# A change to a kernel

A Trainium2 kernel in raw Bass. Each change is traced through the code before it is run; then its result is given, and at the end why.

## The inputs

From the reference program:

~~~python
kernel_name = 'mk_flamingo_gated_d1_seqx_r4_1289a8'
~~~

The reference program's inputs, by name, type and shape:

~~~text
x: float32 [32, 128, 256]
ctx_1024: float32 [32, 128, 256]
g_xattn: float32 [1]
g_ffn: float32 [1]
L0_xattn_w: float32 [1, 1, 256]
L0_xattn_u: float32 [1, 1, 256]
L0_ffn_clip_x: float32 [1]
L0_ffn_clip_down: float32 [1]
L0_ffn_w_gate: float32 [704, 256]
L0_ffn_w_up: float32 [704, 256]
L0_ffn_w_down: float32 [256, 704]
~~~

## The kernel

This version passes the check below.

~~~python
from contextlib import ExitStack
import concourse.bass as bass
from concourse import mybir
ALU = mybir.AluOpType
ACT = mybir.ActivationFunctionType
AX = mybir.AxisListType
F32 = mybir.dt.float32
BF16 = mybir.dt.bfloat16
I8 = mybir.dt.int8
P = 128
QMAX = 127.0
EPS = 1e-5
def wait(engine, semaphore, value):
    if isinstance(value, int) and value <= 0:
        return
    engine.wait_ge(semaphore, value)
def gated_rwkv_ffn(nc, x, ctx_kv, g_xattn, g_ffn, w, u, clip_x, clip_down, w_gate, w_up, w_down, out):
    SEQS, T, C = x.shape
    I = w_gate.shape[0]
    CH = C // P
    GS = 4
    GROUPS = SEQS // GS
    UNIT = GS * T
    GC = GS * C
    TOK = SEQS * T
    KI = I // P
    IR = I - KI * P
    KA = KI + 1
    BT = 1024
    BLOCKS = TOK // BT
    HB = KI * BT + BT // 2
    CK = 8
    CHUNKS = C // CK
    PAIRS = CHUNKS // 2
    CG = C // P
    LAGS = 2 * T - 1
    SLOTS = 6
    BANKS = 6
    HALF = CK * SEQS
    assert T == P and IR == P // 2 and UNIT == 512 and CH == 2 and 2 * HALF == 512 and CG == 2
    with ExitStack() as stack:
        def sb(name, shape, dt=F32):
            return stack.enter_context(nc.sbuf_tensor(name, shape, dt))
        def sem(name):
            return stack.enter_context(nc.semaphore(name))
        x_all = sb("x_all", [P, SEQS * C])
        z_t = sb("z_t", [P, CH, TOK])
        xq = sb("xq", [P, 2, 2, CH, 512], BF16)
        wgT = sb("wgT", [P, CH, KA * P], BF16)
        wuT = sb("wuT", [P, CH, KA * P], BF16)
        wdT = sb("wdT", [P, KA, C], BF16)
        w_scale = sb("w_scale", [P, 2, KA])
        ident = sb("ident", [P, P])
        ident_b = sb("ident_b", [P, P], BF16)
        ones = sb("ones", [P, P])
        flip = sb("flip", [P, P])
        small = sb("small", [P, 64])
        peaks = sb("peaks", [P, GROUPS])
        h_peaks = sb("h_peaks", [P, BLOCKS * KA])
        down_row = sb("down_row", [P, 2, C])
        silu_out = sb("silu_out", [P, 2, BT])
        up_out = sb("up_out", [P, BT])
        hidden = sb("hidden", [P, BLOCKS * HB])
        x8 = sb("x8", [P, 2, CH, 512], I8)
        h8_space = sb("h8_space", [P, 2 * HB // 4])
        WC = KA * C
        w_int = sb("w_int", [P, WC], I8)
        w_intb = sb("w_intb", [P, WC], BF16)
        ekp = hidden[:, 0:2 * SEQS * C]
        ek, pk = [ekp.rearrange("p (c q b) -> p q c b", q=2, b=SEQS)[:, q, :, :] for q in range(2)]
        at = 2 * SEQS * C
        ring = [hidden[:, at + i * GC:at + (i + 1) * GC] for i in range(SLOTS)]
        assert at + SLOTS * GC <= BLOCKS * HB and CK * T == GC
        def lag_tile(j):
            return ring[(GROUPS + j) % SLOTS].rearrange("p (g t) -> p g t", t=T)
        z_all = hidden[:, 0:SEQS * C]
        z_flat = z_t[:, :, :].rearrange("p h n -> p (h n)")
        ez = z_flat.rearrange("p (c b) -> p c b", b=SEQS)
        late = silu_out[:, :, :].rearrange("p s n -> p (s n)")
        den = h8_space[:, WC:WC + 2 * 512].rearrange("p (s n) -> p s n", s=2)
        rden = late[:, 0:2 * 512].rearrange("p (s n) -> p s n", s=2)
        mixed = late[:, 2 * 512:4 * 512].rearrange("p (s c b) -> p s c b", s=2, b=SEQS)
        lnd = up_out[:, 0:512]
        lag_w = late[:, 0:CG * LAGS].rearrange("p (i j) -> p i j", i=CG)
        lag_row = down_row[:, :, :].rearrange("p j c -> p (j c)")[:, 0:LAGS]
        xq_flat = xq[:, :, :, :, :].rearrange("p a b c d -> p (a b c d)").bitcast(F32)
        w_nat = [xq_flat[:, 0:WC], h8_space[:, 0:WC], xq_flat[:, 0:WC]]
        hq = z_flat[:, 0:HB].bitcast(BF16).rearrange("p (s n) -> p s n", s=2)
        ffn = [tile.rearrange("p (s n) -> p s n", s=4) for tile in (z_flat[:, HB:HB + 4 * 512], late)]
        h8 = h8_space[:, :].bitcast(I8).rearrange("p (s n) -> p s n", s=2)
        silu_even = [silu_out[:, 0, :], h8_space[:, 0:BT]]
        up_even = [up_out[:, :], h8_space[:, BT:2 * BT]]
        lag_dram = nc.dram_tensor("lag_w", [P, CG * LAGS], F32, kind="Internal")
        ps = stack.enter_context(nc.psum_tensor("ps", [P, 8, 512], F32))
        TURN = 6
        def z_bank(g):
            return (2, 6, 0)[g % 3]
        def pieces(b):
            return [(k, k + 1) for k in range(KA)] if b == 0 else [(0, KA // 2), (KA // 2, KA)]
        def piece(b, k):
            before = 0 if b == 0 else KA + 2 * (b - 1)
            return before + (k + 1 if b == 0 else 1 + k // (KA // 2))
        EVEN = (KA + 1) // 2
        ODD = KA // 2
        SUMS = TOK // (2 * T)
        dve_sums = [n for n in range(SUMS) if n >= SUMS - 8 and n % 4 >= 2]
        pool_sums = [n for n in range(SUMS) if n not in dve_sums]
        def turned(g):
            return ps[:, 2 * (g % 3):2 * (g % 3) + 2, :].rearrange("p a n -> p (a n)")
        def group(tile, g):
            return tile[:, :, g * GS:(g + 1) * GS]
        names = ["g_x", "g_f", "clx", "cld", "tanh_x", "tanh_f", "sgx", "sgd", "s_x", "inv_x", "s_h", "inv_h",
                 "top", "out_scale"]
        S = {n: small[:, i:i + 1] for i, n in enumerate(names)}
        wu = small[:, 16:16 + 2 * CG]
        down_scale = small[:, 24:26]
        down_inv = small[:, 26:28]
        top_all = small[:, 28:29]
        w_inv = sb("w_inv", [P, 2, KA])
        down_diag = sb("down_diag", [P, CH, P])
        mix_scale = sb("mix_scale", [P, 2, KA])
        bn1 = sb("bn1", [P, GS, 6])
        mv1 = sb("mv1", [P, SEQS, 2])
        ve1 = sb("ve1", [P, GS])
        rs1 = sb("rs1", [P, GS])
        nr1 = sb("nr1", [P, SEQS])
        mr1 = sb("mr1", [P, SEQS])
        bn2 = sb("bn2", [P, SEQS, 2, 6])
        mv2 = sb("mv2", [P, SEQS, 2])
        ve2 = sb("ve2", [P, GS])
        rs2 = sb("rs2", [P, SEQS])
        nr2 = sb("nr2", [P, SEQS])
        mr2 = sb("mr2", [P, SEQS])
        consts = sb("consts", [P, 3, GS])
        s = {n: sem(n) for n in (
            "gate_in", "up_in", "down_in", "g_x_in", "g_f_in", "clx_in", "cld_in", "w_in", "u_in",
            "ones_set", "ident_set", "flip_set", "lags_set", "lag_done", "lag_stored",
            "tanh_done", "clips_done", "prep",
            "w_rec", "w_quant", "w_cast", "w_turned", "w_stored",
            "ctx_back", "ek_done", "pk_done", "ab_done", "den_done", "ln_done", "rden_done", "mix_done", "x1_done",
            "bn1_done", "mv1_done", "ve1_done", "rs1_done", "sc1_done", "ez_done",
            "bn2_done", "mv2_done", "ve2_done", "rs2_done", "sc2_done", "z_done", "zT", "z_kept", "peak_done",
            "top_done", "topT",
            "scale_x", "x8_done", "xq_done", "gate_done", "up_done", "silu_done", "up_kept", "h_even", "h_odd",
            "hpeak_done", "h_top_done", "h_topT", "row_ps",
            "h8_done", "hq_done", "down_done", "ffn_done", "sum_done", "dve_sum_done", "out_done")}
        x_in = [sem(f"x_in{g}") for g in range(GROUPS)]
        ring_in = [sem(f"ring_in{i}") for i in range(SLOTS)]
        weights_in = s["gate_in"], s["up_in"], s["down_in"]
        block = stack.enter_context(nc.Block())
        x_v = x.rearrange("b t c -> t b c")
        ctx_v = ctx_kv.rearrange("b t c -> t b c")
        out_v = out.rearrange("b t c -> t b c")
        def seqs(tile, first, n):
            return tile[:, first * C:(first + n) * C].rearrange("p (b c) -> p b c", c=C)
        def half_bank(j, q):
            return ps[:, j % BANKS, :].rearrange("p (c q b) -> p q c b", q=2, b=SEQS)[:, q, :, :]
        @block.sync
        def _(sp):
            def load_values(name, src):
                sp.dma_start(S[name], src.rearrange("(a b) -> a b", a=1).broadcast_to([P, 1])) \
                    .then_inc(s[name + "_in"], 16)
            def load_ctx(g):
                if g >= SLOTS:
                    sp.wait_ge(s["ctx_back"], g - SLOTS + 1)
                sp.dma_start(ring[g % SLOTS].rearrange("p (b c) -> p b c", c=C),
                             ctx_v[:, g * GS:(g + 1) * GS, :]).then_inc(ring_in[g % SLOTS], 16)
            def load_x(g):
                sp.dma_start(seqs(x_all, g * GS, GS), x_v[:, g * GS:(g + 1) * GS, :]).then_inc(x_in[g], 16)
            def load_lags(j):
                before = GROUPS + j - SLOTS
                if before < GROUPS:
                    sp.wait_ge(s["ctx_back"], before + 1)
                else:
                    sp.wait_ge(s["ab_done"], before - GROUPS + 1)
                src = bass.AP(lag_dram, j * CK * LAGS, [[1, P], [LAGS, CK], [1, T]])
                sp.dma_start(lag_tile(j), src).then_inc(ring_in[(GROUPS + j) % SLOTS], 16)
            def load_weights(m):
                if m < 2:
                    src = (w_gate, w_up)[m]
                    rows = w_nat[m].rearrange("p (k c) -> p k c", c=C)
                    sp.dma_start(rows[:, 0:KI, :],
                                 src[0:KI * P, :].rearrange("(k p) c -> p k c", p=P)).then_inc(weights_in[m], 16)
                    for half in range(2):
                        sp.dma_start(rows[half * IR:(half + 1) * IR, KI, :],
                                     src[KI * P:I, :]).then_inc(weights_in[m], 16)
                else:
                    down, src = w_nat[m].rearrange("p (h i) -> p h i", h=CH), w_down.rearrange("(h p) i -> p h i", p=P)
                    sp.wait_ge(s["w_quant"], 1)
                    sp.dma_start(down[:, :, 0:I], src).then_inc(weights_in[m], 16)
                    sp.dma_start(down[:, :, I:KA * P], src[:, :, KI * P:I]).then_inc(weights_in[m], 16)
            with nc.allow_non_contiguous_dma("256 values, once"):
                sp.dma_start(wu[:, 0:CG], w.rearrange("a b (p i) -> p (a b i)", i=CG)).then_inc(s["w_in"], 16)
                sp.dma_start(wu[:, CG:2 * CG], u.rearrange("a b (p i) -> p (a b i)", i=CG)).then_inc(s["u_in"], 16)
            load_values("g_x", g_xattn)
            for g in range(GROUPS):
                load_x(g)
            for g in range(GROUPS):
                load_ctx(g)
            sp.wait_ge(s["lag_stored"], 16)
            for j in range(CHUNKS):
                load_lags(j)
                if j == 5:
                    load_weights(0)
                if j == 9:
                    load_weights(1)
                if j == 14:
                    load_weights(2)
                if j == 20:
                    load_values("g_f", g_ffn)
                    load_values("clx", clip_x)
                    load_values("cld", clip_down)
            for n in range(SUMS):
                if n in dve_sums:
                    sp.wait_ge(s["dve_sum_done"], dve_sums.index(n) + 1)
                else:
                    sp.wait_ge(s["sum_done"], pool_sums.index(n) + 1)
                sp.dma_start(out_v[:, 2 * n:2 * n + 2, :], seqs(x_all, 2 * n, 2)).then_inc(s["out_done"], 16)
            sp.wait_ge(s["out_done"], 16 * SUMS)
        @block.gpsimd
        def _(pool):
            nc.gpsimd.iota(lag_row[:, 0:T], [[-1, T]], base=T - 2, channel_multiplier=0,
                           allow_small_or_imprecise_dtypes=True).then_inc(s["lags_set"], 1)
            nc.gpsimd.iota(lag_row[:, T:LAGS], [[1, T - 1]], base=0, channel_multiplier=0,
                           allow_small_or_imprecise_dtypes=True).then_inc(s["lags_set"], 1)
            nc.gpsimd.memset(ones[:, :], 1.0).then_inc(s["ones_set"], 1)
            for i, value in enumerate((-0.5, EPS, -1.0)):
                nc.gpsimd.memset(consts[:, i, :], value).then_inc(s["ones_set"], 1)
            pool.wait_ge(s["ones_set"], 4)
            nc.gpsimd.affine_select(out=ident[:, :], in_=ones[:, :], compare_op=ALU.is_equal, fill=0.0, base=0,
                                    pattern=[[-1, P]], channel_multiplier=1).then_inc(s["ident_set"], 1)
            pool.wait_ge(s["ident_set"], 1)
            nc.gpsimd.tensor_copy(ident_b[:, :], ident[:, :]).then_inc(s["ident_set"], 1)
            pool.wait_ge(s["ident_set"], 2)
            nc.gpsimd.affine_select(out=flip[:, :], in_=ones[:, :], compare_op=ALU.is_equal, fill=0.0, base=1 - P,
                                    pattern=[[1, P]], channel_multiplier=1).then_inc(s["flip_set"], 1)
            def rstd1(g):
                pool.wait_ge(s["mv1_done"], g + 1)
                mean, var = mv1[:, g * GS:(g + 1) * GS, 0], mv1[:, g * GS:(g + 1) * GS, 1]
                nr, mr = nr1[:, g * GS:(g + 1) * GS], mr1[:, g * GS:(g + 1) * GS]
                nc.gpsimd.tensor_tensor(ve1[:, :], var, consts[:, 1, :], ALU.add).then_inc(s["ve1_done"], 1)
                pool.wait_ge(s["ve1_done"], g + 1)
                nc.gpsimd.tensor_tensor(rs1[:, :], ve1[:, :], consts[:, 0, :], ALU.pow).then_inc(s["rs1_done"], 1)
                pool.wait_ge(s["rs1_done"], g + 1)
                nc.gpsimd.tensor_tensor(nr, rs1[:, :], consts[:, 2, :], ALU.mult)
                nc.gpsimd.tensor_tensor(mr, rs1[:, :], mean, ALU.mult).then_inc(s["sc1_done"], 1)
            def rstd2(g):
                pool.wait_ge(s["mv2_done"], g + 1)
                mean, var = mv2[:, g * GS:(g + 1) * GS, 0], mv2[:, g * GS:(g + 1) * GS, 1]
                rs, nr, mr = [t[:, g * GS:(g + 1) * GS] for t in (rs2, nr2, mr2)]
                nc.gpsimd.tensor_tensor(ve2[:, :], var, consts[:, 1, :], ALU.add).then_inc(s["ve2_done"], 1)
                pool.wait_ge(s["ve2_done"], g + 1)
                nc.gpsimd.tensor_tensor(rs, ve2[:, :], consts[:, 0, :], ALU.pow).then_inc(s["rs2_done"], 1)
                pool.wait_ge(s["rs2_done"], 2 * g + 1)
                nc.gpsimd.tensor_tensor(nr, rs, consts[:, 2, :], ALU.mult).then_inc(s["rs2_done"], 1)
                pool.wait_ge(s["rs2_done"], 2 * g + 2)
                nc.gpsimd.tensor_tensor(mr, nr, mean, ALU.mult).then_inc(s["sc2_done"], 1)
            def residual(m):
                pool.wait_ge(s["mix_done"], 2 * m + 2)
                xs = x_all[:, :].rearrange("p (b c) -> p b c", c=C)[:, :, 2 * m * CK:2 * (m + 1) * CK]
                nc.gpsimd.tensor_tensor(xs, xs, mixed[:, m % 2, :, :].rearrange("p c b -> p b c"),
                                        ALU.add).then_inc(s["x1_done"], 1)
            for g in range(GROUPS):
                rstd1(g)
            for m in range(PAIRS):
                residual(m)
            for g in range(GROUPS):
                rstd2(g)
            with pool.Fori(0, BLOCKS // 2) as pair:
                b = 2 * pair
                for i in range(2 * EVEN):
                    half, k = i // EVEN, 2 * (i % EVEN)
                    pool.wait_ge(s["silu_done"], KA * (b + half) + k + 3)
                    pool.wait_ge(s["up_kept"], EVEN * (b + 1) + i + 1)
                    nc.gpsimd.tensor_tensor(hidden[:, bass.ds((b + half) * HB + k * BT, BT)], silu_even[i % 2],
                                            up_even[i % 2], ALU.mult).then_inc(s["h_even"], 1)
            for n in pool_sums:
                pool.wait_ge(s["ffn_done"], n + 1)
                xs = x_all[:, n * 2 * C:(n + 1) * 2 * C]
                nc.gpsimd.tensor_tensor(xs, xs, ffn[n // 4 % 2][:, n % 4, :], ALU.add).then_inc(s["sum_done"], 1)
        @block.scalar
        def _(act):
            act.wait_ge(s["g_x_in"], 16)
            nc.scalar.activation(S["tanh_x"], S["g_x"], ACT.Tanh).then_inc(s["tanh_done"], 1)
            nc.scalar.preload_act_table_set("natural_log_exp_and_others")
            def lag_weights():
                act.wait_ge(s["lags_set"], 2)
                act.wait_ge(s["w_in"], 16)
                for i in range(CG):
                    nc.scalar.activation(lag_w[:, i, :], lag_row, ACT.Exp, scale=wu[:, i:i + 1]) \
                        .then_inc(s["lag_done"], 1)
                act.wait_ge(s["u_in"], 16)
                act.wait_ge(s["lag_done"], CG)
                nc.scalar.activation(lag_w[:, :, T - 1], wu[:, CG:2 * CG], ACT.Exp).then_inc(s["lag_done"], 1)
                act.wait_ge(s["lag_done"], CG + 1)
                act.dma_start(lag_dram[:, :], lag_w.rearrange("p i j -> p (i j)")).then_inc(s["lag_stored"], 16)
            def exp_k(g):
                act.wait_ge(s["ctx_back"], g + 1)
                nc.scalar.activation(group(ek, g), turned(g).rearrange("p (b c) -> p c b", c=C), ACT.Exp).then_inc(s["ek_done"], 1)
            def exp_z(g):
                act.wait_ge(s["sc1_done"], g + 1)
                xs = seqs(x_all[:, :], g * GS, GS)
                for i in range(GS):
                    n = g * GS + i
                    last = nc.scalar.activation(ez[:, :, n], xs[:, i, :], ACT.Exp,
                                                scale=nr1[:, n:n + 1], bias=mr1[:, n:n + 1])
                last.then_inc(s["ez_done"], 1)
            def reciprocal(m):
                act.wait_ge(s["den_done"], 2 * m + 2)
                wait(act, s["rden_done"], m)
                nc.scalar.activation(lnd, den[:, m % 2, :], ACT.Ln).then_inc(s["ln_done"], 1)
                act.wait_ge(s["ln_done"], m + 1)
                wait(act, s["mix_done"], 2 * m - 2)
                nc.scalar.activation(rden[:, m % 2, :], lnd, ACT.Exp, scale=-1.0).then_inc(s["rden_done"], 1)
            def normalise(g):
                act.wait_ge(s["sc2_done"], g + 1)
                xs = seqs(x_all[:, :], g * GS, GS)
                for i in range(GS):
                    n = g * GS + i
                    last = nc.scalar.activation(z_all[:, n * C:(n + 1) * C], xs[:, i, :], ACT.Identity,
                                                scale=rs2[:, n:n + 1], bias=mr2[:, n:n + 1])
                last.then_inc(s["z_done"], 1)
            def keep_z(g):
                act.wait_ge(s["zT"], g + 1)
                nc.scalar.activation(z_t[:, :, g * UNIT:(g + 1) * UNIT], ps[:, z_bank(g):z_bank(g) + 2, :],
                                     ACT.Copy).then_inc(s["z_kept"], 1)
            def quantise_weights(m):
                act.wait_ge(s["w_rec"], m + 1)
                cols, parts, inverse = (C, KA, w_inv[:, m, :]) if m < 2 else (KA * P, CH, down_inv)
                for i in range(parts):
                    last = nc.scalar.activation(w_int[:, i * cols:(i + 1) * cols], w_nat[m][:, i * cols:(i + 1) * cols],
                                                ACT.Copy, scale=inverse[:, i:i + 1])
                last.then_inc(s["w_quant"], 1)
            def cast_weights(m):
                act.wait_ge(s["w_quant"], m + 1)
                wait(act, s["w_turned"], m)
                nc.scalar.activation(w_intb[:, :], w_int[:, :], ACT.Copy).then_inc(s["w_cast"], 1)
            def keep_weights(m):
                act.wait_ge(s["w_turned"], m + 1)
                banks = ps[:, TURN:TURN + 2, 0:KA * P // 2].bitcast(BF16)
                dst = (wgT[:, :, :], wuT[:, :, :], wdT[:, :, :].rearrange("p k (h n) -> p h k n", n=P))[m]
                if m == 2:
                    banks = banks.rearrange("p h (k n) -> p h k n", n=P)
                nc.scalar.activation(dst, banks, ACT.Copy).then_inc(s["w_stored"], 1)
            def exp_clips():
                act.wait_ge(s["clx_in"], 16)
                nc.scalar.activation(S["sgx"], S["clx"], ACT.Exp, scale=-1.0).then_inc(s["clips_done"], 1)
                act.wait_ge(s["cld_in"], 16)
                nc.scalar.activation(S["sgd"], S["cld"], ACT.Exp, scale=-1.0).then_inc(s["clips_done"], 1)
            def tanh_ffn():
                nc.scalar.preload_act_table(ACT.Silu)
                act.wait_ge(s["g_f_in"], 16)
                nc.scalar.activation(S["tanh_f"], S["g_f"], ACT.Tanh).then_inc(s["tanh_done"], 1)
            lag_weights()
            AHEAD = 5
            for g in range(GROUPS + AHEAD):
                if g < GROUPS:
                    exp_z(g)
                if g >= AHEAD:
                    exp_k(g - AHEAD)
            act.wait_ge(s["lag_stored"], 16)
            for m in range(PAIRS):
                reciprocal(m)
                if m == 4:
                    quantise_weights(0)
                    cast_weights(0)
                if m == 6:
                    keep_weights(0)
                    quantise_weights(1)
                    cast_weights(1)
                if m == 8:
                    keep_weights(1)
                if m == 9:
                    quantise_weights(2)
                    cast_weights(2)
                if m == 11:
                    keep_weights(2)
                if m == 12:
                    exp_clips()
            tanh_ffn()
            normalise(0)
            for g in range(1, GROUPS):
                normalise(g)
                keep_z(g - 1)
            def cast_x(b, sl):
                for j in range(2):
                    act.wait_ge(s["x8_done"], 2 * b + j + 1)
                    wait(act, s["up_done"], KA * (b - 1))
                    nc.scalar.activation(xq[:, sl, j, :, :], x8[:, j, :, :], ACT.Copy).then_inc(s["xq_done"], 1)
            keep_z(GROUPS - 1)
            cast_x(0, 0)
            for b in range(BLOCKS):
                for k in range(KA):
                    if k == 2 and b + 1 < BLOCKS:
                        cast_x(b + 1, (b + 1) % 2)
                    cols = BT if k < KI else BT // 2
                    banks = [ps[:, 4 * (k % 2) + 2 * m:4 * (k % 2) + 2 * m + 2, :].rearrange("p a n -> p (a n)")[:, 0:cols]
                             for m in range(2)]
                    act.wait_ge(s["gate_done"], KA * b + k + 1)
                    if b == 0 and k == 0:
                        act.wait_ge(s["scale_x"], 1)
                    even = EVEN * b + k // 2
                    if k % 2 == 0:
                        wait(act, s["h_even"], even - 1)
                    else:
                        wait(act, s["h_odd"], ODD * (b + 1) + k // 2)
                    nc.scalar.activation(silu_out[:, 1, 0:cols] if k % 2 else silu_even[even % 2], banks[0],
                                         ACT.Silu, scale=mix_scale[:, 0, k:k + 1]).then_inc(s["silu_done"], 1)
                    if k % 2 == 0:
                        act.wait_ge(s["up_done"], KA * b + k + 1)
                        nc.scalar.activation(up_even[even % 2], banks[1], ACT.Copy,
                                             scale=mix_scale[:, 1, k:k + 1]).then_inc(s["up_kept"], 1)
            for b in range(BLOCKS):
                for k, end in pieces(b):
                    act.wait_ge(s["h8_done"], piece(b, k))
                    if k == 0:
                        wait(act, s["down_done"], 4 * (b - 1))
                    cols = slice(k * BT, min(end * BT, HB))
                    nc.scalar.activation(hq[:, b % 2, cols], h8[:, b % 2, cols], ACT.Copy).then_inc(s["hq_done"], 1)
        @block.vector
        def _(dve):
            prep = [0]
            def link(ins):
                prep[0] += 1
                ins.then_inc(s["prep"], 1)
                dve.wait_ge(s["prep"], prep[0])
            def product(g):
                dve.wait_ge(s["ek_done"], g + 1)
                nc.vector.tensor_tensor(group(pk, g), group(ek, g), turned(g).rearrange("p (b c) -> p c b", c=C),
                                        ALU.mult).then_inc(s["pk_done"], 1)
            def weight_scales(m):
                dve.wait_ge(weights_in[m], 48 if m < 2 else 32)
                rows = w_nat[m].rearrange("p (k c) -> p k c", c=C if m < 2 else KA * P)
                scale, inverse = (w_scale[:, m, :], w_inv[:, m, :]) if m < 2 else (down_scale, down_inv)
                link(nc.vector.tensor_reduce(scale, rows, AX.X, ALU.max, apply_absolute_value=True))
                link(nc.vector.tensor_scalar(scale, scale, 1.0 / QMAX, None, ALU.mult))
                nc.vector.reciprocal(inverse, scale).then_inc(s["w_rec"], 1)
            def stats1(g):
                dve.wait_ge(x_in[g], 16)
                wait(dve, s["mv1_done"], g)
                xs = seqs(x_all[:, :], g * GS, GS)
                for i in range(GS):
                    last = nc.vector.bn_stats(bn1[:, i, :], xs[:, i, :])
                last.then_inc(s["bn1_done"], 1)
                dve.wait_ge(s["bn1_done"], g + 1)
                for i in range(GS):
                    last = nc.vector.bn_aggr(mv1[:, g * GS + i, :], bn1[:, i, :])
                last.then_inc(s["mv1_done"], 1)
            def stats2(n, h):
                return nc.vector.bn_stats(bn2[:, n, h, :], x_all[:, n * C + h * P:n * C + (h + 1) * P])
            def early_stats(first, n):
                dve.wait_ge(s["x1_done"], PAIRS // 2)
                for i in range(first, first + n):
                    stats2(i, 0)
            def late_stats(g):
                dve.wait_ge(s["x1_done"], PAIRS)
                for i in range(GS):
                    last = stats2(g * GS + i, 1)
                last.then_inc(s["bn2_done"], 1)
                dve.wait_ge(s["bn2_done"], g + 1)
                for i in range(GS):
                    last = nc.vector.bn_aggr(mv2[:, g * GS + i, :], bn2[:, g * GS + i, :, :].rearrange("p h n -> p (h n)"))
                last.then_inc(s["mv2_done"], 1)
            def denominator(j):
                dve.wait_ge(s["ab_done"], j + 1)
                if j == 0:
                    dve.wait_ge(s["ez_done"], GROUPS)
                m, i = j // 2, j % 2
                if i == 0:
                    wait(dve, s["ln_done"], m - 1)
                nc.vector.scalar_tensor_tensor(den[:, m % 2, i * HALF:(i + 1) * HALF].rearrange("p (c b) -> p c b", b=SEQS),
                                               ez[:, j * CK:(j + 1) * CK, :], 1.0, half_bank(j, 0),
                                               ALU.add, ALU.mult).then_inc(s["den_done"], 1)
            def mix(j):
                m, i = j // 2, j % 2
                dve.wait_ge(s["rden_done"], m + 1)
                if i == 0:
                    wait(dve, s["x1_done"], m - 1)
                nc.vector.scalar_tensor_tensor(mixed[:, m % 2, i * CK:(i + 1) * CK, :], half_bank(j, 1), S["tanh_x"],
                                               rden[:, m % 2, i * HALF:(i + 1) * HALF].rearrange("p (c b) -> p c b", b=SEQS),
                                               ALU.mult, ALU.mult).then_inc(s["mix_done"], 1)
            def peak_z(g):
                dve.wait_ge(s["z_done"], g + 1)
                nc.vector.tensor_reduce(peaks[:, g:g + 1], z_all[:, g * GC:(g + 1) * GC], AX.X, ALU.max,
                                        apply_absolute_value=True).then_inc(s["peak_done"], 1)
            def sigmoid_clips():
                dve.wait_ge(s["clips_done"], 2)
                for n in ("sgx", "sgd"):
                    link(nc.vector.tensor_scalar(S[n], S[n], 1.0, None, ALU.add))
                    link(nc.vector.reciprocal(S[n], S[n]))
            def down_diagonals():
                for h in range(CH):
                    link(nc.vector.tensor_scalar(down_diag[:, h, :], ident[:, :], down_scale[:, h:h + 1], None,
                                                 ALU.mult))
            for g in range(GROUPS):
                stats1(g)
            for g in range(GROUPS):
                product(g)
            dve.wait_ge(s["tanh_done"], 1)
            denominator(0)
            denominator(1)
            done = 0
            for m in range(PAIRS):
                if m + 1 < PAIRS:
                    denominator(2 * m + 2)
                mix(2 * m)
                if m + 1 < PAIRS:
                    denominator(2 * m + 3)
                mix(2 * m + 1)
                if m == 3:
                    weight_scales(0)
                if m == 5:
                    weight_scales(1)
                if m == 8:
                    weight_scales(2)
                if m == 9:
                    dve.wait_ge(s["ident_set"], 2)
                    down_diagonals()
                if m == 13:
                    sigmoid_clips()
                if m > 9:
                    n = min(6, SEQS - done)
                    early_stats(done, n)
                    done += n
            assert done == SEQS
            late_stats(0)
            late_stats(1)
            for g in range(2, GROUPS):
                late_stats(g)
                peak_z(g - 2)
            peak_z(GROUPS - 2)
            peak_z(GROUPS - 1)
            def global_peak(tile, prefix, quotient, scale, inverse):
                nc.vector.tensor_reduce(S["top"], tile, AX.X, ALU.max,
                                        apply_absolute_value=True).then_inc(s[prefix + "_done"], 1)
                dve.wait_ge(s[prefix + "T"], 1)
                link(nc.vector.tensor_reduce(top_all, ps[:, 4, 0:P], AX.X, ALU.max))
                link(nc.vector.tensor_scalar(scale, top_all, quotient, 1.0 / QMAX, ALU.mult, ALU.mult))
                link(nc.vector.reciprocal(inverse, scale))
            dve.wait_ge(s["peak_done"], GROUPS)
            global_peak(peaks[:, :], "top", S["sgx"], S["s_x"], S["inv_x"])
            nc.vector.sem_inc(s["h_odd"], ODD)
            def quantise_x(b):
                dve.wait_ge(s["z_kept"], 2 * b + 2)
                for j in range(2):
                    nc.vector.tensor_scalar(x8[:, j, :, :], z_t[:, :, bass.ds(b * BT + j * 512, 512)], S["inv_x"], None,
                                            ALU.mult).then_inc(s["x8_done"], 1)
            quantise_x(0)
            nc.vector.tensor_scalar(mix_scale[:, :, :], w_scale[:, :, :], S["s_x"], None, ALU.mult).then_inc(s["scale_x"], 1)
            dve.wait_ge(s["scale_x"], 1)
            def multiply(b, k):
                cols = BT if k < KI else BT // 2
                dve.wait_ge(s["silu_done"], KA * b + k + 3)
                dve.wait_ge(s["up_done"], KA * b + k + 1)
                nc.vector.scalar_tensor_tensor(
                    hidden[:, bass.ds(b * HB + k * BT, cols)],
                    ps[:, 6:8, :].rearrange("p a n -> p (a n)")[:, 0:cols],
                    mix_scale[:, 1, k:k + 1], silu_out[:, 1, 0:cols], ALU.mult, ALU.mult).then_inc(s["h_odd"], 1)
            def peak(b, k):
                cols = BT if k < KI else BT // 2
                if k % 2:
                    dve.wait_ge(s["h_odd"], ODD * (b + 1) + k // 2 + 1)
                else:
                    dve.wait_ge(s["h_even"], EVEN * b + k // 2 + 1)
                nc.vector.tensor_reduce(h_peaks[:, bass.ds(KA * b + k, 1)], hidden[:, bass.ds(b * HB + k * BT, cols)],
                                        AX.X, ALU.max, apply_absolute_value=True).then_inc(s["hpeak_done"], 1)
            def requantise_x(b):
                dve.wait_ge(s["xq_done"], 2 * b)
                quantise_x(b)
            def hidden_block(b, first, last):
                requantise_x(b + 1) if not last else None
                peak(b - 1, 4) if not first else None
                multiply(b, 1)
                peak(b, 0)
                peak(b, 1)
                multiply(b, 3)
                peak(b, 3)
                multiply(b, 5)
                peak(b, 2)
                peak(b, 5)
            hidden_block(0, True, False)
            with dve.Fori(1, BLOCKS - 1) as b:
                hidden_block(b, False, False)
            hidden_block(BLOCKS - 1, False, True)
            peak(BLOCKS - 1, 4)
            dve.wait_ge(s["hpeak_done"], BLOCKS * KA)
            global_peak(h_peaks[:, :], "h_top", S["sgd"], S["s_h"], S["inv_h"])
            def quantise_h(b):
                for k, end in pieces(b):
                    if k == 0:
                        wait(dve, s["hq_done"], piece(b - 2, KA - 1) if b >= 2 else 0)
                    last = min(end * BT, HB)
                    nc.vector.tensor_scalar(h8[:, b % 2, k * BT:last], hidden[:, b * HB + k * BT:b * HB + last],
                                            S["inv_h"], None, ALU.mult).then_inc(s["h8_done"], 1)
            quantise_h(0)
            dve.wait_ge(s["tanh_done"], 2)
            link(nc.vector.tensor_tensor(S["out_scale"], S["s_h"], S["tanh_f"], ALU.mult))
            dve.wait_ge(s["row_ps"], 1)
            for j in range(2):
                link(nc.vector.tensor_scalar(down_row[:, j, :], ps[:, 6, 0:C], S["out_scale"], None, ALU.mult))
            quantise_h(1)
            for b in range(BLOCKS):
                if b + 2 < BLOCKS:
                    quantise_h(b + 2)
                for i in range(4):
                    n = 4 * b + i
                    dve.wait_ge(s["down_done"], n + 1)
                    wait(dve, s["sum_done"], n - 7)
                    nc.vector.tensor_tensor(ffn[b % 2][:, i, :].rearrange("p (j c) -> p j c", c=C),
                                            ps[:, 4 * (b % 2) + i, :].rearrange("p (j c) -> p j c", c=C),
                                            down_row[:, :, :], ALU.mult).then_inc(s["ffn_done"], 1)
                for n in [n for n in dve_sums if n // 4 == b]:
                    dve.wait_ge(s["ffn_done"], n + 1)
                    xs = x_all[:, n * 2 * C:(n + 1) * 2 * C]
                    nc.vector.tensor_tensor(xs, xs, ffn[b % 2][:, n % 4, :], ALU.add).then_inc(s["dve_sum_done"], 1)
        @block.tensor
        def _(pe):
            def reverse(g):
                pe.wait_ge(ring_in[g % SLOTS], 16 * (g // SLOTS + 1))
                wait(pe, s["pk_done"], g - 2)
                for i in range(2):
                    half = slice(i * GC // 2, (i + 1) * GC // 2)
                    last = nc.tensor.matmul(turned(g)[:, half], flip[:, :], ring[g % SLOTS][:, half], start=True, stop=True)
                last.then_inc(s["ctx_back"], 1)
            def accumulate(j):
                n = GROUPS + j
                pe.wait_ge(ring_in[n % SLOTS], 16 * (n // SLOTS + 1))
                if j == 0:
                    pe.wait_ge(s["pk_done"], GROUPS)
                wait(pe, s["mix_done"], j - BANKS + 1)
                for c in range(CK):
                    end = min(c + 2, CK)
                    last = nc.tensor.matmul(ps[:, j % BANKS, c * 2 * SEQS:end * 2 * SEQS], lag_tile(j)[:, c, :],
                                            ekp[:, (j * CK + c) * 2 * SEQS:(j * CK + end) * 2 * SEQS], start=True, stop=True)
                last.then_inc(s["ab_done"], 1)
            def turn_weights(m):
                pe.wait_ge(s["w_cast"], m + 1)
                wait(pe, s["w_stored"], m)
                for h in range(CH):
                    bank = ps[:, TURN + h, 0:KA * P // 2].bitcast(BF16)
                    for k in range(KA):
                        at_ = k * C + h * P if m < 2 else (h * KA + k) * P
                        last = nc.tensor.transpose(bank[:, k * P:(k + 1) * P], w_intb[:, at_:at_ + P], ident_b[:, :])
                last.then_inc(s["w_turned"], 1)
            def turn_z(g):
                pe.wait_ge(s["z_done"], g + 1)
                if g == 1:
                    pe.wait_ge(s["w_stored"], 3)
                wait(pe, s["z_kept"], g - 2)
                for h in range(CH):
                    for i in range(GS):
                        n = g * GS + i
                        last = nc.tensor.transpose(ps[:, z_bank(g) + h, i * T:(i + 1) * T],
                                                   z_all[:, n * C + h * P:n * C + (h + 1) * P], ident[:, :])
                last.then_inc(s["zT"], 1)
            pe.wait_ge(s["flip_set"], 1)
            for g in range(GROUPS):
                reverse(g)
            for j in range(CHUNKS):
                accumulate(j)
                if j == 10:
                    turn_weights(0)
                if j == 14:
                    turn_weights(1)
                if j == 20:
                    turn_weights(2)
            for g in range(GROUPS):
                turn_z(g)
            def every_partition(prefix):
                pe.wait_ge(s[prefix + "_done"], 1)
                nc.tensor.transpose(ps[:, 4, 0:P], S["top"].broadcast_to([P, P]),
                                    ident[:, :]).then_inc(s[prefix + "T"], 1)
            every_partition("top")
            pe.sem_inc(s["up_kept"], EVEN)
            pe.sem_inc(s["silu_done"], 2)
            pe.wait_ge(s["z_kept"], GROUPS - 1)
            def gate_up(b, sl):
                for k in range(KA):
                    for m, wT in ((0, wgT), (1, wuT)):
                        if m == 0:
                            pe.wait_ge(s["silu_done"], KA * b + k + 1)
                        elif k % 2 == 0:
                            pe.wait_ge(s["up_kept"], EVEN * (b + 1) + k // 2)
                        else:
                            pe.wait_ge(s["h_odd"], ODD * (b + 1) + k // 2)
                        for j in range(2):
                            if k == 1 and m == 1 and j == 0:
                                pe.wait_ge(s["z_kept"], GROUPS)
                            if k == 0 and m == 0:
                                pe.wait_ge(s["xq_done"], 2 * b + j + 1)
                            for h in range(CH):
                                dst = ps[:, 4 * (k % 2) + 2 * m + j, :] if k < KI else \
                                    ps[j * IR:(j + 1) * IR, 4 * (k % 2) + 2 * m, :]
                                rows_ = P if k < KI else IR
                                last = nc.tensor.matmul(dst, wT[:, h, k * P:k * P + rows_], xq[:, sl, j, h, :],
                                                        start=(h == 0), stop=(h == CH - 1))
                        last.then_inc(s[("gate_done", "up_done")[m]], 1)
            with pe.Fori(0, BLOCKS, 2) as b:
                for sl in range(2):
                    gate_up(b + sl, sl)
            pe.wait_ge(s["h_odd"], ODD * (BLOCKS + 1))
            every_partition("h_top")
            for h in range(CH):
                last = nc.tensor.matmul(ps[:, 6, h * P:(h + 1) * P], ones[:, :], down_diag[:, h, :], start=True, stop=True)
            last.then_inc(s["row_ps"], 1)
            def down(b, sl):
                for first, end in pieces(b):
                    pe.wait_ge(s["hq_done"], piece(b, first))
                    for i in range(4):
                        if first == 0:
                            wait(pe, s["ffn_done"], 4 * (b - 2) + i + 1)
                        for k in range(first, end):
                            for j in range(2):
                                t = 2 * i + j
                                if k < KI:
                                    lhs, rhs = hq[:, sl, k * BT + t * P:k * BT + (t + 1) * P], wdT[:, k, :]
                                else:
                                    rows_ = slice(IR, P) if t * P >= BT // 2 else slice(0, IR)
                                    col = KI * BT + t * P % (BT // 2)
                                    lhs, rhs = hq[rows_, sl, col:col + P], wdT[rows_, KI, :]
                                last = nc.tensor.matmul(ps[:, 4 * sl + i, j * C:(j + 1) * C], lhs, rhs,
                                                        start=(k == 0 and j == 0), stop=(k == KA - 1),
                                                        skip_group_check=True)
                        if end == KA:
                            last.then_inc(s["down_done"], 1)
            for b in range(BLOCKS):
                down(b, b % 2)
_INS = ['x', 'ctx_1024', 'g_xattn', 'g_ffn', 'L0_xattn_w', 'L0_xattn_u', 'L0_ffn_clip_x', 'L0_ffn_clip_down',
        'L0_ffn_w_gate', 'L0_ffn_w_up', 'L0_ffn_w_down']
def kernel(**inputs):
    import numpy as _np
    import concourse.bacc as _bacc
    from concourse import mybir as _mybir
    from concourse.bass_utils import run_bass_kernel_spmd as _run
    nc = _bacc.Bacc("TRN2", target_bir_lowering=False, num_devices=1)
    arrays, args = {}, []
    for name in _INS:
        a = _np.ascontiguousarray(inputs[name])
        arrays[f"in_{name}"] = a
        args.append(nc.dram_tensor(f"in_{name}", a.shape, _mybir.dt.from_np(a.dtype), kind="ExternalInput").ap())
    out = nc.dram_tensor("out_0", arrays["in_x"].shape, _mybir.dt.float32, kind="ExternalOutput").ap()
    gated_rwkv_ffn(nc, *args, out)
    r = _run(nc, [arrays], core_ids=[0])
    return r.results[0]["out_0"]
~~~

## The check

Each version is built for the chip and then run in the instruction-level simulator with its race detector on. The run must end, and the outputs must be finite and agree with the reference within bounds. A version can fail by a data race, a semaphore race, a deadlock, NaN or inf, wrong values, a read of memory that it has not written, or a refusal by the build. The simulator fills memory that was never written with NaN and refuses most reads of bytes that still belong to an earlier tile.

## Change 1, to the kernel above

~~~diff
--- before.py
+++ after.py
@@ -194,12 +194,14 @@
                 sp.dma_start(wu[:, CG:2 * CG], u.rearrange("a b (p i) -> p (a b i)", i=CG)).then_inc(s["u_in"], 16)
             load_values("g_x", g_xattn)
             for g in range(GROUPS):
-                load_x(g)
-            for g in range(GROUPS):
                 load_ctx(g)
+                if g >= SLOTS - 2:
+                    load_x(g - SLOTS + 2)
             sp.wait_ge(s["lag_stored"], 16)
             for j in range(CHUNKS):
                 load_lags(j)
+                if j < 4:
+                    load_x(GROUPS - 4 + j)
                 if j == 5:
                     load_weights(0)
                 if j == 9:
@@ -352,12 +354,12 @@
                 act.wait_ge(s["g_f_in"], 16)
                 nc.scalar.activation(S["tanh_f"], S["g_f"], ACT.Tanh).then_inc(s["tanh_done"], 1)
             lag_weights()
-            AHEAD = 5
+            AHEAD = GROUPS
             for g in range(GROUPS + AHEAD):
                 if g < GROUPS:
-                    exp_z(g)
+                    exp_k(g)
                 if g >= AHEAD:
-                    exp_k(g - AHEAD)
+                    exp_z(g - AHEAD)
             act.wait_ge(s["lag_stored"], 16)
             for m in range(PAIRS):
                 reciprocal(m)
@@ -493,9 +495,9 @@
                     link(nc.vector.tensor_scalar(down_diag[:, h, :], ident[:, :], down_scale[:, h:h + 1], None,
                                                  ALU.mult))
             for g in range(GROUPS):
+                product(g)
+            for g in range(GROUPS):
                 stats1(g)
-            for g in range(GROUPS):
-                product(g)
             dve.wait_ge(s["tanh_done"], 1)
             denominator(0)
             denominator(1)
~~~

### Trace

1. The diff in order.
   - Sync queue, first loop: `load_ctx(g)` comes first, with `load_x(g - SLOTS + 2)` from g=4. Touches `ring`, `ring_in`, `x_all`, `x_in`.
   - Sync queue, lag loop: `load_x(GROUPS - 4 + j)` for j<4.
   - ScalarE: `AHEAD = GROUPS`, and `exp_k`/`exp_z` are exchanged. Touches `ek`, `ez`, PSUM banks 0-5, `ek_done`, `ez_done`.
   - VectorE: all `product` calls precede all `stats1` calls. Touches `pk`, `bn1`, `mv1`, `pk_done`, `mv1_done`.

2. Sizes. `2 * HALF == 512` with CK=8 gives SEQS=32, hence GROUPS=8, GC=1024, CHUNKS=32, PAIRS=16. The peak calls run k from 0 to 5, so KA=6, KI=5, HB=5632. `hidden` has 22528 columns: `ekp` takes 0-16383 and six ring slots take 16384-22527. No allocation changes.

3. Is every x group loaded exactly once? For g=4,5,6,7 the first loop issues x groups 0,1,2,3. For j=0,1,2,3 the lag loop issues 4,5,6,7. Each increments its own `x_in[g]` once by 16, and `stats1(g)` waits for 16. The coverage is complete.

4. Can the ring stall? `load_ctx(6)` waits for `ctx_back` 1 and `load_ctx(7)` for 2. `reverse(0)` and `reverse(1)` need only `flip_set` and ring data, since `wait` skips values at or below zero. `load_x(2)` follows `load_ctx(6)` and nothing in the ctx path needs x. Then `lag_stored` comes from `lag_weights()`, which ScalarE runs before either exp loop; its inputs w, u and `lag_row` need no x. No cycle there.

5. Lag loop. `before = j + 2`, so j=0 waits for `ctx_back` 3, j=3 for 6, j=5 for 8. `reverse(5)` waits for `pk_done` 3 and `reverse(7)` for 5. ScalarE trips g=0..7 now run only `exp_k(g)`, each waiting for `ctx_back` g+1; VectorE runs `product(g)` on `ek_done` g+1 before any stats. The chain reverse, exp_k, product advances with no x wait. The last x load is issued at j=3, before j=6 first waits for `ab_done` 1.

6. ScalarE second half: trips g=8..15 give `exp_z(0)` to `exp_z(7)`. Each waits for `sc1_done`, from `rstd1`, which waits for `mv1_done`, from `stats1`. VectorE reaches `stats1(0)` after `product(7)`, which needs `ek_done` 8, already issued by ScalarE. Meanwhile `accumulate(0)` to `accumulate(4)` need only ring data and `pk_done` 8; `accumulate(5)` computes `mix_done` 5-6+1=0, skipped; j=6 needs 1. `mix(0)` follows `ez_done` 8, reachable from the x loads already issued. That closes the deadlock question.

7. PSUM. `turned(g)` uses bank pair 2*(g%3). `reverse(3)` rewrites banks 0-1 after `pk_done` 1, and `product(0)` itself waited for `ek_done` 1, so both readers are done. `exp_k(4)` and `product(3)` use different pairs. `accumulate(0)` writes bank 0 after `pk_done` 8; accumulate through bank 5 follows the same wait. Formerly stats preceded products, but no PSUM ordering rested on that.

8. Ring reuse. Lag j=0 lands in slot 2, last holding ctx 2, freed by `ctx_back` 3. At j=5, slot 1 held ctx 7, freed by `ctx_back` 8. PE waited for the earlier 16 or 32 in `ring_in` before each of those increments, so no second DMA shares an open count.

9. Does a later writer now overtake an x reader? `residual(0)` writes `x_all` after `mix_done` 2. `mix(0)` is behind `denominator(0)`, which waited for `ez_done` 8; that covers every `exp_z` read. VectorE's `bn_stats` reads precede `mv1_done`, on which those exp_z calls depend through `sc1_done`. The ordering holds.

10. First use and aliases. `ez` lives in `z_t`, untouched before `exp_z`; `lag_w` lives in `silu_out`, and the `lag_stored` wait still precedes the first `rden` write. `denominator(0)` still waits for `ab_done` 1 and `ez_done` 8. `bn1` reuse still has `wait(dve, s["mv1_done"], g)`, and its read waits for `bn1_done`. `tanh_x` still has its wait before the mixes.

11. Operands are the same instructions in a new order, those on ScalarE all `Exp`, so legality and values are unchanged. The riskiest new access is the late x stream (groups 4-7) read by `stats1` and `exp_z`; `dve.wait_ge(x_in[g], 16)` and the `mv1_done`/`sc1_done` chain close it. The forecast is a pass.

Verdict before the run: it passes the check (chance of passing: 96 in 100).

### Result

The version passed the check. It also gave the right result on a Trainium2 chip.

## Why change 1 passed

A near version deadlocked:

~~~text
DeadlockException: Deadlock detected!
simulate(): machine quiescent with 74 timeline(s) still parked — deadlock:
  core 0 I-1622: parked on SemWait { wait: SyncWait { sync_type: semaphore, id: 125, ant_name: Some("pk_done"), wait_mode: sem_ge_imm, wait_value: Some(8), wait_reg: None }, receive_overhead_ns: 29 }
  core 0 I-198: parked on SemWait { wait: SyncWait { sync_type: semaphore, id: 133, ant_name: Some("mv1_done"), wait_mode: sem_ge_imm, wait_value: Some(1), wait_reg: None }, receive_overhead_ns: 35 }
[cut]
~~~

From that version to this one:

~~~diff
--- before.py
+++ after.py
@@ -355,5 +355,5 @@
                 nc.scalar.activation(S["tanh_f"], S["g_f"], ACT.Tanh).then_inc(s["tanh_done"], 1)
             lag_weights()
-            AHEAD = 5
+            AHEAD = GROUPS
             for g in range(GROUPS + AHEAD):
                 if g < GROUPS:
~~~

The change makes VectorE run every `product(g)` before any `stats1(g)`. ScalarE must therefore finish all eight `exp_k` before it waits for `sc1_done`. `AHEAD = GROUPS` does this: trips 0 to 7 issue only `exp_k`, and `exp_z(0)` first appears in trip 8, by which time nothing still needed by `product(7)` is queued behind it.

With `AHEAD = 5`, trip 5 issues `exp_k(5)` and then `exp_z(0)`, which waits for `sc1_done` 1. That needs `rstd1(0)`, which waits for `mv1_done` 1, set by `stats1(0)`. VectorE would be held in `product(6)`, waiting for `ek_done` 7, and `exp_k(6)` stands behind `exp_z(0)` on ScalarE. This closes the cycle.

The message fits. The wait for `mv1_done` 1 matches `rstd1(0)`, and the wait for `pk_done` 8 matches `accumulate(0)`, since only six products can finish. The ScalarE and VectorE waits lie in the cut part, so those two are derived from the code. The deciding rule comes from the code: each engine executes its waits in program order, so an `exp_k` behind a blocked `exp_z` cannot run.

The trace in hindsight. The forecast was right. Step 6 decided it: `stats1(0)` follows `product(7)`, which needs `ek_done` 8, and ScalarE issues all eight `exp_k` before `exp_z(0)`. Step 5 supplies the reverse, exp, product chain free of x waits. Step 11 names the late x stream as the riskiest access, while the near version's run points at the exp order that step 6 had closed. The pass settles the doubts over a stall in steps 4 to 6. The clean race-detector run agrees with steps 7 to 10, and the chip run gave the right result.

To carry over. When two per-group loops swap places on one engine, follow the waits of the loop now placed first back through the other engines. Check that a look-ahead constant issues every instruction the first loop needs before any instruction that depends on the second.
